# Ordering of the vector engine's level-by-level merges into the attention matrix tiles

A Trainium2 kernel in raw Bass, reviewed for correctness before it was run.

## The reference

~~~python
import numpy as np
import jax
import jax.numpy as jnp
def _softmax(x, axis=-1):
    return jax.nn.softmax(x, axis=axis)
def _gelu(x):
    return jax.nn.gelu(x, approximate=True)
def _silu(x):
    return jax.nn.silu(x)
def _sigmoid(x):
    return jax.nn.sigmoid(x)
def _layernorm(x, axis=-1, eps=1e-05):
    m = jnp.mean(x, axis=axis, keepdims=True)
    v = jnp.var(x, axis=axis, keepdims=True)
    return (x - m) / jnp.sqrt(v + eps)
def _scatter_add(tgt, idx, src, axis=0):
    return tgt.at[idx].add(src)
def _segment_sum(src, seg, n):
    return jax.ops.segment_sum(src, seg, n)
kernel_name = 'mk_sandwich_d1_jaxref_r8_87afa9'
def setup_inputs(seed: int=0):
    np.random.seed(seed)
    _w = jnp.asarray
    def _L0_attn_setup():
        import jax, jax.numpy as jnp
        import numpy as np
        from jax import lax
        D_MODEL = 128
        N_HEADS = 8
        D_HEAD = 64
        D_INNER = N_HEADS * D_HEAD
        B, T = (4, 512)
        LN_EPS = 1e-05
        NORM_EPS = 1e-12
        key = jax.random.key(seed)
        ks = jax.random.split(key, 6)
        s_proj = (2.0 / (D_MODEL + D_INNER)) ** 0.5
        x = jax.random.normal(ks[0], (B, T, D_MODEL), jnp.float32)
        Wq = jax.random.normal(ks[1], (D_MODEL, D_INNER), jnp.float32) * s_proj
        Wk = jax.random.normal(ks[2], (D_MODEL, D_INNER), jnp.float32) * s_proj
        Wv = jax.random.normal(ks[3], (D_MODEL, D_INNER), jnp.float32) * s_proj
        Wa = jax.random.normal(ks[4], (D_MODEL, D_INNER), jnp.float32) * s_proj
        ba = jnp.full((D_INNER,), 3.0, jnp.float32)
        Wo = jax.random.normal(ks[5], (D_INNER, D_MODEL), jnp.float32) * s_proj
        gamma = jnp.ones((D_MODEL,), jnp.float32)
        beta = jnp.zeros((D_MODEL,), jnp.float32)
        return {'x': x, 'Wq': Wq, 'Wk': Wk, 'Wv': Wv, 'Wa': Wa, 'ba': ba, 'Wo': Wo, 'gamma': gamma, 'beta': beta}
    _L0_attn_in = _L0_attn_setup()
    def _L0_ffn_setup():
        import jax, jax.numpy as jnp
        import numpy as np
        B, S, D = (1, 256, 128)
        E, K, F = (8, 2, 176)
        NS = 2
        SCALE = 2.5
        def _swiglu_mlp(x, wg, wu, wd):
            return jax.nn.silu(x @ wg) * (x @ wu) @ wd
        key = jax.random.key(seed)
        ks = jax.random.split(key, 8)
        s = 0.02
        return {'hidden_states': jax.random.normal(ks[0], (B, S, D), jnp.float32), 'gate_w': jax.random.normal(ks[1], (E, D), jnp.float32) * s, 'w_gate': jax.random.normal(ks[2], (E, D, F), jnp.float32) * s, 'w_up': jax.random.normal(ks[3], (E, D, F), jnp.float32) * s, 'w_down': jax.random.normal(ks[4], (E, F, D), jnp.float32) * s, 'sw_gate': jax.random.normal(ks[5], (D, F * NS), jnp.float32) * s, 'sw_up': jax.random.normal(ks[6], (D, F * NS), jnp.float32) * s, 'sw_down': jax.random.normal(ks[7], (F * NS, D), jnp.float32) * s}
    _L0_ffn_in = _L0_ffn_setup()
    _d = {'L0_attn_x': _L0_attn_in['x'], 'L0_attn_Wq': _L0_attn_in['Wq'], 'L0_attn_Wk': _L0_attn_in['Wk'], 'L0_attn_Wv': _L0_attn_in['Wv'], 'L0_attn_Wa': _L0_attn_in['Wa'], 'L0_attn_ba': _L0_attn_in['ba'], 'L0_attn_Wo': _L0_attn_in['Wo'], 'L0_attn_gamma': _L0_attn_in['gamma'], 'L0_attn_beta': _L0_attn_in['beta'], 'L0_ffn_gate_w': _L0_ffn_in['gate_w'], 'L0_ffn_w_gate': _L0_ffn_in['w_gate'], 'L0_ffn_w_up': _L0_ffn_in['w_up'], 'L0_ffn_w_down': _L0_ffn_in['w_down'], 'L0_ffn_sw_gate': _L0_ffn_in['sw_gate'], 'L0_ffn_sw_up': _L0_ffn_in['sw_up'], 'L0_ffn_sw_down': _L0_ffn_in['sw_down']}
    _x0 = _d['L0_attn_x']
    _d['L0_attn_x'] = jax.random.normal(jax.random.fold_in(jax.random.key(seed), 1), (8, 1024, 128), dtype=_x0.dtype)
    del _x0
    return _d
def reference(L0_attn_x, L0_attn_Wq, L0_attn_Wk, L0_attn_Wv, L0_attn_Wa, L0_attn_ba, L0_attn_Wo, L0_attn_gamma, L0_attn_beta, L0_ffn_gate_w, L0_ffn_w_gate, L0_ffn_w_up, L0_ffn_w_down, L0_ffn_sw_gate, L0_ffn_sw_up, L0_ffn_sw_down):
    def _L0_attn_ref(x, Wq, Wk, Wv, Wa, ba, Wo, gamma, beta):
        import jax, jax.numpy as jnp
        import numpy as np
        from jax import lax
        D_MODEL = 128
        N_HEADS = 8
        D_HEAD = 64
        D_INNER = N_HEADS * D_HEAD
        B, T = (4, 512)
        LN_EPS = 1e-05
        NORM_EPS = 1e-12
        Bx, Tx, _ = x.shape
        residual = x
        mu = jnp.mean(x, axis=-1, keepdims=True)
        var = jnp.var(x, axis=-1, keepdims=True)
        xn = (x - mu) / jnp.sqrt(var + LN_EPS) * gamma + beta
        def heads(y):
            return jnp.moveaxis(y.reshape(Bx, Tx, N_HEADS, D_HEAD), 1, 0)
        q = heads(xn @ Wq)
        k = heads(xn @ Wk)
        v = heads(xn @ Wv)
        alpha = jax.nn.sigmoid(heads(xn @ Wa + ba))
        knorm = jnp.linalg.norm(k, axis=-1, keepdims=True)
        k = k / jnp.maximum(knorm, NORM_EPS)
        def step(S, inp):
            q_t, k_t, v_t, a_t = inp
            S = a_t[..., None] * S + k_t[..., None] * v_t[..., None, :]
            o_t = jnp.einsum('bhji,bhj->bhi', S, q_t)
            return (S, o_t)
        S0 = jnp.zeros((Bx, N_HEADS, D_HEAD, D_HEAD), x.dtype)
        _, outs = lax.scan(step, S0, (q, k, v, alpha))
        out = jnp.moveaxis(outs, 0, 1).reshape(Bx, Tx, D_INNER) @ Wo
        return out + residual
    def _L0_ffn_ref(hidden_states, gate_w, w_gate, w_up, w_down, sw_gate, sw_up, sw_down):
        import jax, jax.numpy as jnp
        import numpy as np
        B, S, D = (1, 256, 128)
        E, K, F = (8, 2, 176)
        NS = 2
        SCALE = 2.5
        def _swiglu_mlp(x, wg, wu, wd):
            return jax.nn.silu(x @ wg) * (x @ wu) @ wd
        identity = hidden_states
        x = hidden_states.reshape(-1, hidden_states.shape[-1])
        T = x.shape[0]
        logits = x.astype(jnp.float32) @ gate_w.astype(jnp.float32).T
        scores = jax.nn.softmax(logits, axis=-1)
        topk_w, topk_i = jax.lax.top_k(scores, K)
        topk_w = topk_w / (topk_w.sum(-1, keepdims=True) + 1e-20) * SCALE
        combine = jnp.zeros((T, E), jnp.float32).at[jnp.arange(T)[:, None], topk_i].set(topk_w)
        g = jax.nn.silu(jnp.einsum('td,edf->etf', x, w_gate)) * jnp.einsum('td,edf->etf', x, w_up)
        expert_out = jnp.einsum('etf,efd->etd', g, w_down)
        y = jnp.einsum('te,etd->td', combine, expert_out).astype(x.dtype)
        y = y.reshape(identity.shape)
        return y + _swiglu_mlp(identity, sw_gate, sw_up, sw_down)
    x = L0_attn_x
    x = x + _layernorm(_L0_attn_ref(_layernorm(x, axis=-1), L0_attn_Wq, L0_attn_Wk, L0_attn_Wv, L0_attn_Wa, L0_attn_ba, L0_attn_Wo, L0_attn_gamma, L0_attn_beta), axis=-1)
    x = x + _layernorm(_L0_ffn_ref(_layernorm(x, axis=-1), L0_ffn_gate_w, L0_ffn_w_gate, L0_ffn_w_up, L0_ffn_w_down, L0_ffn_sw_gate, L0_ffn_sw_up, L0_ffn_sw_down), axis=-1)
    return x
_drawn_inputs = setup_inputs
def setup_inputs(seed=0):
    import zlib
    import numpy as np
    out = dict(_drawn_inputs(seed))
    spreads = {'L0_attn_ba': (3.0, 0.2), 'L0_attn_gamma': (1.0, 0.2), 'L0_attn_beta': (0.0, 0.1)}
    factors = {}
    for name, (base, spread) in spreads.items():
        noise = np.random.default_rng([zlib.crc32(name.encode()), seed]).standard_normal(out[name].shape)
        drawn = base * np.exp(spread * noise) if base else spread * noise
        out[name] = jnp.asarray(drawn.astype(out[name].dtype))
    for name, factor in factors.items():
        out[name] = (out[name] * factor).astype(out[name].dtype)
    return out
~~~

## The kernel before

This version failed with a data race:

~~~text
RaceCondition: Single-core race (core 0)
WRITE(AT) without proper synchronization with prior op WRITE(AT) which is DVE instruction #36, but this WRITE is only synchronized with DVE instructions through #35.
Prior Instruction I-983 : DVE CopyPredicated out=[dt.float32@AT_set+1:[[2048, 128], [2, 512]]] in=[dt.uint32@MASK_set+1:[[512, 128], [0, 8], [2, 64]], dt.float32@L0_set:[[1024, 128], [1, 512]]]  update:S[a0_merged]++1
Current Instruction I-990 : DVE CopyPredicated out=[dt.float32@AT_set+2:[[2048, 128], [4, 256], [1, 2]]] in=[dt.uint32@MASK_set+130:[[512, 128], [0, 8], [4, 32], [1, 2]], dt.float32@L0_set+512:[[1024, 128], [1, 512]]]  update:S[a0_merged]++1
~~~

Parts that the change does not touch are left out, as marked.

~~~python
import concourse.bass as bass
from concourse import mybir
from contextlib import ExitStack
F32 = mybir.dt.float32
F32R = mybir.dt.float32r
U32 = mybir.dt.uint32
ALU = mybir.AluOpType
ACT = mybir.ActivationFunctionType
AX = mybir.AxisListType
B, SEQ, D = 8, 1024, 128
H, DH = 8, 64
P = 128
NT = 4
GT = NT * P
NG = B * SEQ // GT
NP_ = H // 2
SEQ_GROUPS = SEQ // GT
E, F, NS, TOPK, SCALE = 8, 176, 2, 2, 2.5
EF = E * F
FT = EF // P
SF = F * NS
FTILES = [(t, P) for t in range(FT)] + [(FT, P), (FT + 1, P), (FT + 2, SF - 2 * P)]
NF = len(FTILES)
LN_EPS, NORM_EPS = 1e-5, 1e-12
LEVELS = [0, 1, 2, 4, 8, 16, 32, 64]
BLOCKS = LEVELS.index(16)
BANK = {l: 1 - l % 2 for l in range(1, len(LEVELS))}
T_AT = {2: 0, 4: 256, 8: 384, 16: 448, 32: 480, 64: 496, 128: 504}
class AttentionSems:
    def __init__(self, sem):
# ... lines 31 to 47 left out
        self.lv_done = sem("lv_done")
        self.merged = sem("merged")
        self.placed = sem("placed")
        self.q_up = sem("q_up")
# ... lines 52 to 60 left out
        self.all = [self.link, self.var_ready, self.rstd_ready, self.wo_done, self.wo_read, self.proj_done, self.act_evac,
                    self.sq_read, self.n2_ready, self.rn_ready, self.v_scaled, self.q_one, self.t_ready, self.xhat_ready,
                    self.xt_done, self.xn_tmp, self.xh_ready, self.lv_done, self.merged, self.placed, self.q_up, self.k_up,
                    self.carried, self.kv_done, self.s_step, self.within_done, self.o_done, self.ot_ready,
                    self.xh2_ready, self.xt2_ready]
# ... lines 66 to 117 left out
def build(nc, x, Wq, Wk, Wv, Wa, ba, Wo, gamma, beta, gate_w, w_gate, w_up, w_down, sw_gate, sw_up, sw_down,
# ... lines 119 to 122 left out
    with top:
        def sbuf(ctx, name, shape, dt=F32):
            return ctx.enter_context(nc.sbuf_tensor(name, shape, dt))
        def sem(name):
            return top.enter_context(nc.semaphore(name))
# ... lines 128 to 130 left out
        X = sbuf(top, "X", [P, NG * NT, D])
        LG = sbuf(top, "LG", [P, NG * NT, E])
        ident = sbuf(top, "ident", [P, P])
        ST = sbuf(top, "ST", [P, NT, 6])
        MV = sbuf(top, "MV", [P, NT, 2])
        VE = sbuf(top, "VE", [P, NT])
        RS = sbuf(top, "RS", [P, NT])
        HALF = sbuf(top, "HALF", [P, NT * H])
        XHAT = sbuf(top, "XHAT", [P, NT, D])
        XH2 = sbuf(top, "XH2", [P, NT, D])
        OSUM = sbuf(top, "OSUM", [P, NT, D])
        XTMP = sbuf(top, "XTMP", [P, GT])
        XH = sbuf(top, "XH", [P, 2, GT], F32R)
        XL = sbuf(top, "XL", [P, 2, GT], F32R)
# ... lines 145 to 153 left out
        with att:
            WH = sbuf(att, "WH", [P, 4, H * DH], F32R)
            WL = sbuf(att, "WL", [P, 4, H * DH], F32R)
            WO = sbuf(att, "WO", [P, NP_, D])
            GW = sbuf(att, "GW", [P, E])
            BA = sbuf(att, "BA", [P, NP_])
            GB = sbuf(att, "GB", [P, 2])
            MASK = sbuf(att, "MASK", [P, 4, P], U32)
            X1 = sbuf(att, "X1", [P, 2, NT, D])
            Q0 = sbuf(att, "Q0", [P, 2, 2, GT])
            Q = sbuf(att, "Q", [P, NP_, 2, GT])
            K = sbuf(att, "K", [P, NP_, GT])
            KSQ = sbuf(att, "KSQ", [P, 2, GT])
            N2 = sbuf(att, "N2", [P, NT, H])
            RN = sbuf(att, "RN", [P, NT, H])
            AL = sbuf(att, "AL", [P, NP_, GT])
            TT = sbuf(att, "TT", [P, NP_, GT])
            V = sbuf(att, "V", [P, NT, H * DH])
            AT = sbuf(att, "AT", [P, 2, NT * 2, P])
            OT = sbuf(att, "OT", [P, NP_, GT])
            KTOK = sbuf(att, "KTOK", [P, 2, NT, P])
            S = sbuf(att, "S", [P, NP_, NT + 1, P])
            XT2 = sbuf(att, "XT2", [P, GT])
            RAW = Q[:, :, 0, :]
            L = [att.enter_context(nc.psum_tensor(f"L{i}", [P, 2 * NT * P], F32)) for i in range(2)]
            PJ = [att.enter_context(nc.psum_tensor(f"PJ{i}", [P, GT], F32)) for i in range(2)]
            OB = [att.enter_context(nc.psum_tensor(f"OB{i}", [P, GT], F32)) for i in range(2)]
# ... lines 181 to 192 left out
            A = [AttentionSems(lambda name: sem(f"a{i}_{name}")) for i in range(2)]
# ... lines 194 to 242 left out
            START = [("n", t) for t in range(NT)] + [(w, p) for p in (0, 1) for w in "kqa"]
            TAIL = [("x", 0), ("k", 2), ("q", 2), ("a", 2)]
            MIDDLE = [("v", t) for t in range(NT)] + [("r", 0), ("r", 1)]
            BEFORE_SECOND = [(w, 3) for w in "kqa"] + [("l", 0)]
            END = [("r", 2), ("r", 3)]
            def attention_block(g, hf, first=False, final=False):
# ... lines 249 to 254 left out
                NL = len(LEVELS)
                lv = lambda c, l, i: (c * NL + l) * 2 + i + 1
                up = lambda c, l, i: (c * (NL - 1) + l - 1) * 2 + i + 1
                mg = lambda c, l, i: (c * BLOCKS + l) * 2 + i + 1
                pl = lambda c, l, i: (c * (NL - BLOCKS) + l - BLOCKS) * 2 + i + 1
                with nc.Block() as block:
# ... lines 261 to 264 left out
                    def _(pe):
# ... lines 266 to 293 left out
                        def level(c, l, i):
# ... lines 295 to 301 left out
                            elif l == 1:
                                pe.wait_ge(s.q_one, p + 1)
                                pe.wait_ge(s.merged, mg(c, 0, i))
                            else:
                                pe.wait_ge(s.q_up, up(c, l - 1, i))
                                pe.wait_ge(s.k_up, up(c, l - 1, i))
                                if 2 < l < BLOCKS + 2:
                                    pe.wait_ge(s.merged, mg(c, l - 2, i))
                                elif l >= BLOCKS + 2:
                                    pe.wait_ge(s.placed, pl(c, l - 2, i))
# ... lines 312 to 331 left out
                        def within_tiles(c, i):
                            p = 2 * c + i
                            pe.wait_ge(s.merged, mg(c, BLOCKS - 1, i))
                            pe.wait_ge(s.placed, pl(c, NL - 1, i))
                            pe.wait_ge(s.v_scaled, NT)
# ... lines 337 to 360 left out
                                else:
                                    pe.wait_ge(s.carried, 1)
                                for h in range(2):
                                    last = nc.tensor.matmul(OB[i][h * DH:(h + 1) * DH, t * P:(t + 1) * P],
                                                            S[:, p, t, h * DH:(h + 1) * DH], Q[:, p, h, t * P:(t + 1) * P],
                                                            start=False, stop=True, skip_group_check=True)
                            last.then_inc(s.o_done, 1)
                        for it in START[:NT]:
                            item(*it)
                        if not first:
                            output_product(s)
                        for it in START[NT:]:
                            item(*it)
                        for l in range(NL):
                            both(0, l)
                            if l >= NL - len(TAIL):
                                item(*TAIL[l - NL + len(TAIL)])
                        for t in range(NT):
                            item("v", t)
                        for i in range(2):
                            within_tiles(0, i)
                            item("r", i)
                        if not final:
                            pe.wait_ge(s.xhat_ready, 1)
                            for t in range(NT):
                                last = nc.tensor.transpose(L[1][:, GT + t * P:GT + (t + 1) * P], XHAT[:, t, :], ident[:, :])
                            last.then_inc(s.xt_done, 1)
                        for i in range(2):
                            key_values(0, i)
                        for it in BEFORE_SECOND:
                            item(*it)
                        for l in range(NL):
                            both(1, l)
                            if l in (NL - 4, NL - 3):
                                from_states(0, l - NL + 4)
                        for i in range(2):
                            within_tiles(1, i)
                            item("r", 2 + i)
                        for i in range(2):
                            key_values(1, i)
                        for i in range(2):
                            from_states(1, i)
                    @block.scalar
                    def _(act):
                        def item(kind, n):
                            if kind == "v" or (kind, n) not in at_item:
                                return
                            i = at_item[kind, n]
                            act.wait_ge(s.proj_done, i + 1)
                            bank = PJ[i % 2]
                            if kind == "k":
                                last = nc.scalar.activation(K[:, n, :], bank[:, :], ACT.Copy)
                            elif kind == "n":
                                if n >= 2:
                                    act.wait_ge(s.sq_read, n - 1)
                                last = nc.scalar.activation(KSQ[:, n % 2, :], bank[:, :], ACT.Square)
                            elif kind == "q":
                                if n >= 2:
                                    act.wait_ge(s.q_one, n - 1)
                                    act.wait_ge(s.lv_done, lv(0, 0, n - 2))
                                for h in range(2):
                                    rows = slice(h * DH, (h + 1) * DH)
                                    last = nc.scalar.activation(Q0[rows, n % 2, h, :], bank[rows, :], ACT.Copy)
                            elif kind == "a":
                                last = nc.scalar.activation(AL[:, n, :], bank[:, :], ACT.Sigmoid, bias=BA[:, n:n + 1])
                            elif kind == "x":
                                last = nc.scalar.activation(XT2[:, :], bank[:, :], ACT.Copy)
                            elif kind == "l":
                                last = nc.scalar.activation(group_of(LG, g - 1), bank[:, 0:NT * E].rearrange("p (t e) -> p t e", e=E), ACT.Copy)
                            else:
                                last = nc.scalar.activation(KTOK[:, n % 2, :, :].rearrange("p t k -> p (t k)"), bank[:, :], ACT.Copy)
                            last.then_inc(s.act_evac, 1)
                        def place(c, l):
                            sz = LEVELS[l]
                            for i in range(2):
                                act.wait_ge(s.lv_done, lv(c, l, i))
                                act.wait_ge(s.merged, mg(c, BLOCKS - 1, i))
                                for b in range(0, P, 2 * sz):
                                    at = BANK[l] * GT
                                    last = nc.scalar.activation(AT[b:b + sz, i, :, b + sz:b + 2 * sz],
                                                                L[i][b:b + sz, at:at + 2 * NT * sz].rearrange("p (n i) -> p n i", i=sz), ACT.Copy)
                                last.then_inc(s.placed, 1)
                        def take_outputs(c, i):
                            act.wait_ge(s.o_done, 2 * c + i + 1)
                            nc.scalar.activation(OT[:, 2 * c + i, :], OB[i][:, :], ACT.Copy).then_inc(s.ot_ready, 1)
                        for it in START:
                            item(*it)
                        for l in range(NL - len(TAIL), NL):
                            if l >= BLOCKS:
                                place(0, l)
                            item(*TAIL[l - NL + len(TAIL)])
                        for it in MIDDLE:
                            item(*it)
                        for it in BEFORE_SECOND:
                            item(*it)
                        if not final:
                            act.wait_ge(s.xn_tmp, 1)
                            nc.scalar.activation(XH[:, 1 - hf, :], XTMP[:, :], ACT.Copy).then_inc(s.xh_ready, 1)
                        take_outputs(0, 0)
                        for l in range(BLOCKS, NL):
                            place(1, l)
                            if l == BLOCKS:
                                take_outputs(0, 1)
                        for it in END:
                            item(*it)
                        for i in range(2):
                            take_outputs(1, i)
                    @block.gpsimd
                    def _(pool):
                        def first_runs(p):
                            pool.wait_ge(s.act_evac, evac("a", p))
                            nc.gpsimd.tensor_tensor(Q[:, p, :, :], Q0[:, p % 2, :, :],
                                                    AL[:, p, :].unsqueeze(1).broadcast_to([P, 2, GT]), ALU.mult).then_inc(s.q_one, 1)
                        def gate_products(c):
                            pair = slice(2 * c, 2 * c + 2)
                            for n, sz in enumerate((2, 4, 8, 16, 32, 64, 128)):
                                src = AL[:, pair, :] if sz == 2 else TT[:, pair, T_AT[sz // 2]:T_AT[sz // 2] + 2 * GT // sz]
                                src = src.rearrange("p n (m two) -> p n m two", two=2)
                                if n:
                                    pool.wait_ge(s.t_ready, 7 * c + n)
                                nc.gpsimd.tensor_tensor(TT[:, pair, T_AT[sz]:T_AT[sz] + GT // sz], src[:, :, :, 0],
                                                        src[:, :, :, 1], ALU.mult).then_inc(s.t_ready, 1)
                        def update(c, l, i):
                            p, sz = 2 * c + i, LEVELS[l]
                            pool.wait_ge(s.lv_done, lv(c, l, i))
                            if sz > 1:
                                pool.wait_ge(s.t_ready, 7 * c + l - 1)
                            q = Q[:, p, :, :].rearrange("p h (m two s) -> p h m two s", two=2, s=sz)[:, :, :, 1, :]
                            t = run_products(p, sz)[:, :, 0].unsqueeze(1).unsqueeze(3).broadcast_to([P, 2, GT // sz // 2, sz])
                            nc.gpsimd.tensor_tensor(q, q, t, ALU.mult).then_inc(s.q_up, 1)
                        norm = norms(s)
                        roots = 0
                        for _ in range(0 if first else 2):
                            roots += 1
                            norm.roots(pool, roots)
                        first_runs(0)
                        first_runs(1)
                        gate_products(0)
                        for l in range(1, NL):
                            for i in range(2):
                                update(0, l, i)
                            if l <= NT:
                                pool.wait_ge(s.n2_ready, 1)
                                nc.gpsimd.tensor_tensor(RN[:, l - 1, :], N2[:, l - 1, :], HALF[:, 0:H], ALU.pow).then_inc(s.rn_ready, 1)
                        if not final:
                            norm.roots(pool, roots + 1)
                        first_runs(2)
                        if not final:
                            norm.roots(pool, roots + 2)
                        first_runs(3)
                        gate_products(1)
                        if not final:
                            pool.wait_ge(s.xh_ready, 1)
                            nc.gpsimd.tensor_tensor(XL[:, 1 - hf, :], XTMP[:, :], XH[:, 1 - hf, :].bitcast(F32), ALU.subtract)
                        for l in range(1, NL):
                            for i in range(2):
                                update(1, l, i)
                    @block.vector
                    def _(v):
                        link, norm = Link(v, s.link), norms(s)
                        def squared_norms():
                            for t in range(NT):
                                v.wait_ge(s.act_evac, evac("n", t))
                                nc.vector.tensor_reduce(N2[:, t, :], KSQ[:, t % 2, :].rearrange("p (h d) -> p h d", d=DH), AX.X, ALU.add).then_inc(s.sq_read, 1)
                            v.wait_ge(s.sq_read, NT)
                            nc.vector.tensor_scalar(N2[:, :, :], N2[:, :, :], NORM_EPS ** 2, None, ALU.max).then_inc(s.n2_ready, 1)
                        def scale_values():
                            for t in range(NT):
                                v.wait_ge(s.rn_ready, t + 1)
                                i = at_item["v", t]
                                v.wait_ge(s.proj_done, i + 1)
                                nc.vector.tensor_tensor(V[:, t, :].rearrange("p (h d) -> p h d", d=DH),
                                                        PJ[i % 2][:, :].rearrange("p (h d) -> p h d", d=DH),
                                                        RN[:, t, :].unsqueeze(2).broadcast_to([P, H, DH]), ALU.mult).then_inc(s.v_scaled, 1)
                        def levels(c):
                            for l, sz in enumerate(LEVELS):
                                for i in range(2):
                                    p = 2 * c + i
                                    v.wait_ge(s.lv_done, lv(c, l, i))
                                    if l:
                                        if sz > 1:
                                            v.wait_ge(s.t_ready, 7 * c + l - 1)
                                        k = K[:, p, :].rearrange("p (m two s) -> p m two s", two=2, s=sz)[:, :, 0, :]
                                        t = run_products(p, sz)[:, :, 1].unsqueeze(2).broadcast_to([P, GT // sz // 2, sz])
                                        nc.vector.tensor_tensor(k, k, t, ALU.mult).then_inc(s.k_up, 1)
                                    if l == 0:
                                        if c:
                                            v.wait_ge(s.within_done, i + 1)
                                        nc.vector.tensor_tensor(AT[:, i, :, :], L[i][:, :].rearrange("p (n i) -> p n i", i=P),
                                                                ident[:, :].unsqueeze(1).broadcast_to([P, 2 * NT, P]), ALU.mult).then_inc(s.merged, 1)
                                    elif l < BLOCKS:
                                        m = P // sz // 2
                                        seconds = lambda ap: ap.rearrange("p n (m two s) -> p n m two s", two=2, s=sz)[:, :, :, 1, :]
                                        got = L[i][:, BANK[l] * GT:(BANK[l] + 1) * GT].rearrange("p (n m s) -> p n m s", m=m, s=sz)
                                        mask = seconds(MASK[:, l - 1, :].unsqueeze(1)).broadcast_to([P, 2 * NT, m, sz])
                                        nc.vector.copy_predicated(seconds(AT[:, i, :, :]), mask, got).then_inc(s.merged, 1)
                        def states(c):
                            for i in range(2):
                                p = 2 * c + i
                                v.wait_ge(s.kv_done, p + 1)
                                for t in range(NT):
                                    kv = L[i][:, t * P:(t + 1) * P]
                                    if t:
                                        v.wait_ge(s.s_step, p * NT + t)
                                    if t == 0 and hf == 0:
                                        ins = nc.vector.tensor_copy(S[:, p, 1, :], kv)
                                    else:
                                        ins = nc.vector.scalar_tensor_tensor(S[:, p, t + 1, :], S[:, p, t, :],
                                                                             TT[:, p, T_AT[128] + t:T_AT[128] + t + 1], kv, ALU.mult, ALU.add)
                                    ins.then_inc(s.s_step, 1)
                        squared_norms()
                        if hf:
                            nc.vector.tensor_copy(S[:, :, 0, :], S[:, :, NT, :]).then_inc(s.carried, 1)
                            v.wait_ge(s.carried, 1)
                        if not first:
                            add_residual(v, s, hf)
                            output_norm(v, link, norm, s, g)
                        else:
                            v.wait_ge(load_rest, 16)
                        levels(0)
                        if not final:
                            double_norm(v, link, norm, g + 1, 1 - hf, s.xhat_ready)
                        scale_values()
                        if not final:
                            xt_stage_dve(v, s, s.xn_tmp, L[1][:, GT:])
                        states(0)
                        levels(1)
                        states(1)
            def run_products(p, sz):
                src = AL[:, p, :] if sz == 1 else TT[:, p, T_AT[sz]:T_AT[sz] + GT // sz]
                return src.rearrange("p (m two) -> p m two", two=2)
            def output_product(s):
                for t in range(NT):
                    for p in range(NP_):
                        last = nc.tensor.matmul(OB[0][:, t * P:(t + 1) * P], OT[:, p, t * P:(t + 1) * P], WO[:, p, :],
                                                start=(p == 0), stop=(p == NP_ - 1))
                last.then_inc(s.wo_done, 1)
            def add_residual(v, s, hf):
                v.wait_ge(s.wo_done, 1)
                nc.vector.tensor_tensor(OSUM[:, :, :], OB[0][:, :].rearrange("p (t d) -> p t d", d=D), X1[:, 1 - hf, :, :], ALU.add).then_inc(s.wo_read, 1)
                v.wait_ge(s.wo_read, 1)
            def output_norm(v, link, norm, s, g):
                link(norm(v, link, lambda t: OSUM[:, t, :], lambda t: OSUM[:, t, :]))
                x2 = group_of(X, g - 1)
                link(nc.vector.tensor_tensor(x2, x2, OSUM[:, :, :], ALU.add))
                norm(v, link, lambda t: group_tile(g - 1, t), lambda t: XH2[:, t, :]).then_inc(s.xh2_ready, 1)
            with nc.Block() as block:
                @block.gpsimd
                def _(pool):
                    nc.gpsimd.memset(Q[:, :, :, :], 0.0)
                @block.sync
                def _(sp):
                    clear(sp, A[1])
            attention_block(0, 0, first=True)
            with nc.Fori(0, NG // 2 - 1) as b:
                attention_block(b * 2 + 1, 1)
                attention_block(b * 2 + 2, 0)
            attention_block(NG - 1, 1, final=True)
            with nc.Block() as block:
                s = A[0]
                @block.tensor
                def _(pe):
                    output_product(s)
                    pe.wait_ge(s.xh2_ready, 1)
                    for t in range(NT):
                        last = nc.tensor.transpose(PJ[0][:, t * P:(t + 1) * P], XH2[:, t, :], ident[:, :])
                    last.then_inc(s.xt_done, 1)
                    pe.wait_ge(s.xt2_ready, 1)
                    for t in range(NT):
                        last = nc.tensor.matmul(PJ[1][:, t * E:(t + 1) * E], XT2[:, t * P:(t + 1) * P], GW[:, :], start=True, stop=True)
                    last.then_inc(s.proj_done, 1)
                @block.vector
                def _(v):
                    add_residual(v, s, 0)
                    output_norm(v, Link(v, s.link), norms(s), s, NG)
                @block.gpsimd
                def _(pool):
                    norm = norms(s)
                    norm.roots(pool, 1)
                    norm.roots(pool, 2)
                @block.scalar
                def _(act):
                    act.wait_ge(s.xt_done, 1)
                    nc.scalar.activation(XT2[:, :], PJ[0][:, :], ACT.Copy).then_inc(s.xt2_ready, 1)
                    act.wait_ge(s.proj_done, 1)
                    nc.scalar.activation(group_of(LG, NG - 1), PJ[1][:, 0:NT * E].rearrange("p (t e) -> p t e", e=E), ACT.Copy)
        moe = ExitStack()
        with moe:
            COLS = EF + SF
            GUH = sbuf(moe, "GUH", [P, 2, COLS], F32R)
            GUL = sbuf(moe, "GUL", [P, 2, COLS], F32R)
            GUR = sbuf(moe, "GUR", [P, 2, COLS])
            WD = sbuf(moe, "WD", [P, NF, D])
            CHL = sbuf(moe, "CHL", [P, NG * NT, 2 * E])
            CH = sbuf(moe, "CH", [P, NG * NT, E], F32R)
            W8 = [sbuf(moe, f"W8_{i}", [P, NG * NT, E]) for i in range(4)]
            R1 = [sbuf(moe, f"R1_{i}", [P, NG * NT, 1]) for i in range(4)]
            RANK = sbuf(moe, "RANK", [P, E])
            SELR = sbuf(moe, "SELR", [2 * E, FT, P])
            SEL = sbuf(moe, "SEL", [2 * E, FT, P], F32R)
            CT = sbuf(moe, "CT", [2 * E, 2, GT], F32R)
            SG = sbuf(moe, "SG", [P, 2, GT])
            TU = sbuf(moe, "TU", [P, 2, GT])
            HG = sbuf(moe, "HG", [P, 2, GT])
            G = [moe.enter_context(nc.psum_tensor(f"G{i}", [P, GT], F32)) for i in range(2)]
            U = [moe.enter_context(nc.psum_tensor(f"U{i}", [P, GT], F32)) for i in range(2)]
            C = [moe.enter_context(nc.psum_tensor(f"C{i}", [P, GT], F32)) for i in range(2)]
            Y = [moe.enter_context(nc.psum_tensor(f"Y{i}", [P, GT], F32)) for i in range(2)]
            M = [MoeSems(lambda name: sem(f"m{i}_{name}")) for i in range(2)]
            def norm_next(v, link, norm, s, g):
                norm(v, link, lambda t: tile_of(g, t), lambda t: XHAT[:, t, :]).then_inc(s.xhat_ready, 1)
            def tile_of(g, t):
                if isinstance(g, int):
                    return X[:, g * NT + t, :]
                return X[:, bass.ds(g * NT + t, 1), :].rearrange("p o d -> p (o d)")
            def transpose_next(pe, s, g, slot):
                pe.wait_ge(s.xhat_ready, 1)
                for t in range(NT):
                    last = nc.tensor.transpose(C[0][:, t * P:(t + 1) * P], XHAT[:, t, :], ident[:, :])
                last.then_inc(s.xt_done, 1)
                for t in range(NT):
                    src = CHT[:, t, :]
                    last = nc.tensor.transpose(C[1][0:2 * E, t * P:(t + 1) * P], src, ident[:, :])
                last.then_inc(s.ct_done, 1)
            CHT = sbuf(moe, "CHT", [P, NT, 2 * E])
            def take_next_dve(v, s, slot):
                v.wait_ge(s.xt_done, 1)
                nc.vector.tensor_copy(XTMP[:, :], C[0][:, :]).then_inc(s.xtmp, 1)
            def take_next_act(act, s, slot):
                act.wait_ge(s.ct_done, 1)
                nc.scalar.activation(CT[:, slot, :], C[1][0:2 * E, :], ACT.Copy).then_inc(s.xh_ready, 1)
                act.wait_ge(s.xtmp, 1)
                nc.scalar.activation(XH[:, slot, :], XTMP[:, :], ACT.Copy).then_inc(s.xh_ready, 1)
            def take_next_pool(pool, s, slot):
                pool.wait_ge(s.xh_ready, 2)
                nc.gpsimd.tensor_tensor(XL[:, slot, :], XTMP[:, :], XH[:, slot, :].bitcast(F32), ALU.subtract)
            with nc.Block() as block:
                s = M[0]
                @block.sync
                def _(sp):
                    for i, (we, ws) in enumerate(((w_gate, sw_gate), (w_up, sw_up))):
                        sp.dma_start(GUR[:, i, 0:EF].rearrange("p (e f) -> p e f", f=F), we.rearrange("e d f -> d e f")).then_inc(load_ffn, 16)
                        sp.dma_start(GUR[:, i, EF:], ws).then_inc(load_ffn, 16)
                    sp.dma_start(SELR[:, :, :], c_sel).then_inc(load_ffn, 16)
                    sp.dma_start(RANK[:, :], c_rank).then_inc(load_ffn, 16)
                    sp.dma_start(WD[:, 0:FT, :], w_down.rearrange("e f d -> (e f) d").rearrange("(t p) d -> p t d", p=P)).then_inc(load_ffn, 16)
                    sp.dma_start(WD[:, FT:FT + 2, :], sw_down[0:2 * P, :].rearrange("(t p) d -> p t d", p=P)).then_inc(load_ffn, 16)
                    sp.dma_start(WD[0:SF - 2 * P, FT + 2, :], sw_down[2 * P:SF, :]).then_inc(load_ffn, 16)
                    sp.wait_ge(load_ffn, 9 * 16)
                @block.vector
                def _(v):
                    link = Link(v, s.link)
                    m = lambda r: r[:, :, :].broadcast_to([P, NG * NT, E])
                    rank = RANK[:, :].unsqueeze(1).broadcast_to([P, NG * NT, E])
                    score, work, one, two = (w[:, :, :] for w in W8)
                    top1, top2, aux, tot = (r[:, :, :] for r in R1)
                    tt = lambda o, a, b, op: link(nc.vector.tensor_tensor(o, a, b, op))
                    most = lambda o, a: link(nc.vector.tensor_reduce(o, a, AX.X, ALU.max))
                    norm_next(v, link, norms(s), s, 0)
                    most(aux, LG[:, :, :])
                    nc.vector.tensor_tensor(score, LG[:, :, :], m(R1[2]), ALU.subtract).then_inc(s.exp_in, 1)
                    v.wait_ge(s.exp_done, 1)
                    link(nc.vector.tensor_reduce(tot, score, AX.X, ALU.add))
                    link(nc.vector.reciprocal(tot, tot))
                    tt(score, score, m(R1[3]), ALU.mult)
                    v.wait_ge(load_ffn, 9 * 16)
                    def pick(chosen, best):
                        most(best, score)
                        tt(work, score, best.broadcast_to([P, NG * NT, E]), ALU.is_equal)
                        tt(work, work, rank, ALU.mult)
                        most(aux, work)
                        tt(chosen, work, m(R1[2]), ALU.is_equal)
                    pick(one, top1)
                    link(nc.vector.scalar_tensor_tensor(score, one, -2.0, score, ALU.mult, ALU.add))
                    pick(two, top2)
                    tt(one, one, m(R1[0]), ALU.mult)
                    tt(two, two, m(R1[1]), ALU.mult)
                    tt(one, one, two, ALU.add)
                    tt(tot, top1, top2, ALU.add)
                    link(nc.vector.tensor_scalar(tot, tot, 1e-20, None, ALU.add))
                    link(nc.vector.reciprocal(tot, tot))
                    tt(one, one, m(R1[3]), ALU.mult)
                    link(nc.vector.tensor_scalar(one, one, SCALE, None, ALU.mult))
                    link(nc.vector.tensor_copy(CH[:, :, :], one))
                    nc.vector.tensor_copy(CHL[:, :, 0:E], CH[:, :, :].bitcast(F32))
                    link(nc.vector.tensor_tensor(CHL[:, :, E:], one, CH[:, :, :].bitcast(F32), ALU.subtract))
                    nc.vector.tensor_copy(CHT[:, :, :], CHL[:, 0:NT, :]).then_inc(s.routed, 1)
                    take_next_dve(v, s, 0)
                @block.scalar
                def _(act):
                    act.wait_ge(s.exp_in, 1)
# ... lines 752 to 880 left out
_INS = ["L0_attn_x", "L0_attn_Wq", "L0_attn_Wk", "L0_attn_Wv", "L0_attn_Wa", "L0_attn_ba", "L0_attn_Wo", "L0_attn_gamma",
# ... lines 882 to 896 left out
def kernel(**inputs):
# ... lines 898 to 904 left out
    for name, a in {**given, **{f"const_{n}": a for n, a in constants().items()}}.items():
        arrays[name] = a
        args.append(nc.dram_tensor(name, a.shape, _mybir.dt.from_np(a.dtype), kind="ExternalInput").ap())
    out = nc.dram_tensor("out_0", (B, SEQ, D), F32, kind="ExternalOutput").ap()
# ... lines 909 to 912 left out
~~~

## The change

Each head pair's within-chunk attention matrix is built in `AT` level by level. The diagonal comes first, then `copy_predicated` merges the off-diagonal pieces for run lengths 1, 2, 4 and 8, and the scalar engine places the blocks of 16, 32 and 64. The tensor engine alternates PSUM banks, so it can start a level without waiting for the merge of the level before. The change makes each predicated merge wait on `merged` for the previous level's merge into the same `AT` half, so overlapping writes complete in order.

~~~diff
--- before.py
+++ after.py
@@ -552,8 +552,9 @@
                                         m = P // sz // 2
                                         seconds = lambda ap: ap.rearrange("p n (m two s) -> p n m two s", two=2, s=sz)[:, :, :, 1, :]
                                         got = L[i][:, BANK[l] * GT:(BANK[l] + 1) * GT].rearrange("p (n m s) -> p n m s", m=m, s=sz)
                                         mask = seconds(MASK[:, l - 1, :].unsqueeze(1)).broadcast_to([P, 2 * NT, m, sz])
+                                        v.wait_ge(s.merged, mg(c, l - 1, i))
                                         nc.vector.copy_predicated(seconds(AT[:, i, :, :]), mask, got).then_inc(s.merged, 1)
                         def states(c):
                             for i in range(2):
                                 p = 2 * c + i
~~~

## The check

The check is the build for the chip, then a run in the instruction-level simulator with its race detector on. The run must end, and the outputs must be finite and agree with the reference within bounds. The ways it can end:

A. it passes
B. a data race: two accesses to the same memory (SBUF, PSUM or DRAM) that nothing orders, a PSUM bank conflict among them
C. a semaphore race: a wait that different increments can meet, or an increment or clear that is not ordered with a wait and can change what the wait sees
D. deadlock or hang: instructions wait on each other for ever, whether the build finds the cycle, the simulator stops, or the run times out
E. NaN or inf turns up in an output or on the way
F. wrong values: finite, but they differ from the reference by more than the check allows
G. a read of memory that was never written or still holds another tile's data, or an access out of bounds
H. the build refuses the kernel: no space, an operand or instruction that the hardware rules do not allow, or a check of the builder such as low-precision accumulation
I. the chip stops the program with an error

## The review, before the run

**The reported pair.** Level 1 writes the odd columns of `AT[:, 0]`, and level 2 writes columns 2, 3, 6, 7 and so on. They overlap at 3, 7 and so on. The tensor engine enters level 2 after `k_up(c, 1, i)`, which is DVE #35. It takes no wait on merge #36, because `if 2 < l < BLOCKS + 2` starts at level 3 and then waits only for `l - 2`. The new line is `v.wait_ge(s.merged, mg(c, l - 1, i))`.

**Counts.** `BLOCKS` is 5 and `mg(c, l, i) = (c*5 + l)*2 + i + 1`. DVE increments in the order (l, i), so c=0 gives 1..10 and c=1 gives 11..20.
- Level 2, i=0 waits for 3, which is exactly level 1, i=0. Level 4, i=1 of c=1 waits for 18, which is level 3, i=1.
- Only DVE increments `merged`. Every awaited increment is earlier in its own queue, so there is no cycle and no ambiguous increment.
- Levels 1 to 4 all pass through the new line. The wait sits directly before the write it guards.

**Other writers and readers of `AT`.**
- `place` on ACT waits for `mg(c, BLOCKS - 1, i)`, the last merge. Its block regions at 16, 32 and 64 are disjoint. For example, partitions 0–15 take columns 16–31 and partitions 0–31 take columns 32–63.
- Successive `place` calls are not all ordered with each other, so this relies on exact overlap tests. The two unlinked, interleaved writes to `CHL` rely on the same thing.
- `within_tiles` waits for the last merge and for `pl(c, NL - 1, i)`.
- The level 0 overwrite for c=1 waits for `within_done`. That covers PE's reads and, through PE, ACT's placements.

**PSUM banks of `L[i]`.** Odd levels use bank 0 and even levels bank 1.
- Level 1 waits for merge 0, which read both banks; level 2 inherits that.
- Levels 3 to 6 wait for merges 1 to 4, and level 7 waits for `placed` of level 5. Each is the last reader of the bank being rewritten.
- `key_values` and the `L[1][:, GT:]` transposes follow `within_tiles`, which has waited for placement 7.

**K, Q and run products.** DVE's K update and Pool's Q update follow `lv_done(c, l, i)`, and PE's next level waits for both. `t_ready` is `7*c + l - 1` for run length `LEVELS[l]`, which matches `gate_products`. `TT` for 128 reaches DVE through Pool's later `q_up`, then PE, then `lv_done`.

**Progress.** PE does level 5, k2, level 6, q2, level 7, a2. ACT does place 5, k2, place 6, q2, place 7, a2. Level 7 needs only place 5. In the second half, `take_outputs(0, 0)` follows `from_states` at level 4 and `take_outputs(0, 1)` at level 5, matching ACT's order. Pool runs its second root before `first_runs(3)`, so `xhat_ready` does not depend on a3.

**Numerics.** Level 0 uses ungated Q0, and level 1 uses Q0 times alpha. Later levels multiply first-half K by the second run and second-half Q by the first run. Normalising V by 1/|k| is equivalent to normalising K. The added wait changes no values.

**Build.** The earlier version reached the simulator, so shapes and operands were accepted. One more wait adds no operand.

**Least trust.** The earlier run stopped at level 2 of the first group, so everything after that in this schedule is unproven by it. The level 0 waits for c=1 are not shown. They must cover `s_step` and `xn_tmp` on `L`. The `OB` start flags and the `ot_ready` waits in `within_tiles` are also not shown. A second ordering gap there is the likeliest failure, but nothing visible points to one.

Chances: A 70%, B 14%, C 3%, D 4%, E 1%, F 5%, G 1%, H 1%, I 1%.

Forecast: A

## The result

The version passed the check.

## Why

**What the failure shows.** The reported writes are the level 1 and level 2 merges into `AT[:, 0]`. `AT_set+1` with step 2 takes the odd columns. `AT_set+2` with `[4, 256], [1, 2]` takes columns 2, 3, 6, 7 and so on, so column 3 lies in both.

Before the change, DVE's level 2 merge stood behind waits on `lv_done` and on Pool's `t_ready` only, and Pool raises `t_ready` without waiting for any merge. The tensor engine enters level 2 after `pe.wait_ge(s.k_up, up(c, l - 1, i))`. That increment comes from the K product, which stands just before the level 1 merge in DVE's code. This fits "only synchronized with DVE instructions through #35" when the merge is #36.

**What orders the merges now.** `v.wait_ge(s.merged, mg(c, l - 1, i))` stands directly before each `copy_predicated`.
- For `c` = 0 and `i` = 0, levels 1 to 4 wait for 1, 3, 5 and 7. The counts for `c` = 1 are 10 higher.
- Only DVE raises `merged`, and every awaited increment belongs to an earlier DVE instruction. The wait therefore always ends.
- At level 1 the wait repeats what the tensor engine already had from `pe.wait_ge(s.merged, mg(c, 0, i))`.
- By the code, levels 3 and 4 had the same gap. The tensor engine waits there for `mg(c, l - 2, i)`, one merge too early for this purpose. The failed run stopped before it could show that.

The two versions differ by this one line, and the second passes. That settles that the line closes the reported race and that no second fault which this check can see was hidden behind it.

**The neighbouring orders.**
- ACT's `place` writes other blocks of `AT` only after `act.wait_ge(s.merged, mg(c, BLOCKS - 1, i))`.
- The tensor engine reads `AT` after that same count and `pl(c, NL - 1, i)`.
- The `c` = 1 diagonal overwrites `AT` after `v.wait_ge(s.within_done, i + 1)`.
- Within levels 1 to 7, each PSUM half of `L[i]` is rewritten only after its last reader. Level 2 inherits the wait for merge 0 from level 1, levels 3 to 6 wait for merges 1 to 4, and level 7 waits for the level 5 placement.

**Slips that would break it (not run).**
- `mg(c, l - 2, i)` would let level 2 wait for the diagonal only, and the reported race would return, provided the build accepts the count of -1 that it gives at level 1 for `c` = 0, `i` = 0.
- `mg(0, l - 1, i)` would already be met throughout `c` = 1, so the merges of levels 2 to 4 in the second half of each group would be unordered again.
- With `mg(c, l, i)`, the wait stands first in DVE's queue and the merge that supplies the increment stands right after it. For `c` = 0, level 1, `i` = 0 the wait needs 3, only 2 increments come before it, and DVE would wait for ever on its own next instruction.
- With the wait after `copy_predicated`, the write it should guard would already have been issued.

**What is not settled.** No run with the wait kept at some levels and removed at others is shown, so the race at levels 3 and 4 rests on reading. The `MASK` contents are left out. Whether the unordered writes could ever have produced a wrong value is therefore open. The clearing of the semaphore sets between groups is also left out; only the pass vouches for it.

## On a chip

The Trainium skill's page "VectorE: DVE Perf Modes" says that the pipeline drain between VectorE instructions does not make a same-engine read-after-write safe without a semaphore; it reports no measurement of two overlapping writes, so whether the earlier version would have gone wrong on silicon is open. The simulator pass also leaves chip timing open, and the written-bits behaviour of the `start=False` matmuls into `OB`, whose opening flags are in lines left out; nothing shown was run on a chip.

## The review in hindsight

The forecast was right. The deciding step was to explain the report first: level 2 is released by `k_up`, which comes from an instruction before the level 1 merge. The review then counted `mg(c, l - 1, i)` with numbers for both values of `c` and saw that DVE is the only engine that raises `merged`. For the new wait, that closed the race, the semaphore race and the hang in one pass.

It also checked the other writer of `AT`, `place`, by regions and by its wait on the last merge. It traced the reuses of the banks of `L[i]` in levels 1 to 7 back to their last readers, and it named the level 0 waits for `c` = 1 as not shown.

One gap is real but small. The review says that levels 1 to 4 pass through the new line, but not that level 1 did not need it, nor that levels 3 and 4 had the same hole. Comparing the tensor engine's `mg(c, 0, i)` at level 1 and its `mg(c, l - 2, i)` at levels 3 and 4 with the needed `l - 1` would have shown both, and would have shown that a fix for the reported pair alone was not enough.

## What to carry to other kernels

When a race report names two writes of one engine, list every semaphore that releases the second and find which instruction raises each. An increment from the instruction just before the first write does not cover that write. An engine that waits two steps back to reuse alternating banks gives no order between neighbouring steps' writes to a buffer that every step writes, so check such a buffer separately. For a wait on an engine's own semaphore, compute the awaited count at the first and last trip, and confirm that the increment which reaches it stands earlier in the queue.
